# A change to a kernel

A Trainium2 kernel in Tile for eight cores. Each change is traced through the code before it is run; then its result is given, and at the end why.

## The inputs

From the reference program:

~~~python
kernel_name = 'mk_vit_tower_d1_tok_img768_r4_baa32f'
~~~

The reference program's inputs, by name, type and shape, before any split over the cores:

~~~text
x: bfloat16 [128, 3, 64, 64]
L0_tok_W: bfloat16 [192, 768]
L0_tok_b: bfloat16 [192]
L0_attn_W_attn: bfloat16 [192, 576]
L0_attn_b_attn: bfloat16 [576]
L0_attn_W_proj: bfloat16 [192, 192]
L0_attn_b_proj: bfloat16 [192]
L0_ffn_norm_scale: bfloat16 [192]
L0_ffn_gate_w: bfloat16 [16, 192]
L0_ffn_gate_b: bfloat16 [16]
L0_ffn_mlp1_w: bfloat16 [16, 768, 192]
L0_ffn_mlp1_b: bfloat16 [16, 768]
L0_ffn_mlp2_w: bfloat16 [16, 192, 384]
L0_ffn_mlp2_b: bfloat16 [16, 192]
~~~

## The kernel

This version passes the check below.

~~~python
import math
import numpy as np
import ml_dtypes
from concourse import mybir
ACT = mybir.ActivationFunctionType
ALU = mybir.AluOpType
F32 = mybir.dt.float32
BF = mybir.dt.bfloat16
AX = mybir.AxisListType
NH, HD, T, C, E = 12, 16, 16, 192, 16
EPS = 1e-5
ALPHA = 1.702
GLU_CAP = ALPHA * 7.0 / (1.0 + math.exp(-ALPHA * 7.0))
def input_shard_spec():
    ranks = ("core_a", "core_b", "hbm")
    return {
        "x": (ranks, None, None, None),
        "L0_ffn_mlp1_w": (ranks, None, None),
        "L0_ffn_mlp2_w": (ranks, None, None),
    }
def _bf16_constants():
    parts = {}
    parts["ident"] = np.eye(128, dtype=np.float32)
    sel = np.zeros((128, 128), np.float32)
    for p in range(128):
        sel[p, (p // 16) * 16:(p // 16) * 16 + 16] = 1.0
    parts["bd"] = sel
    qm = np.zeros((128, 96), np.float32)
    for p in range(96):
        qm[p, (p // 16) * 16:(p // 16) * 16 + 16] = 1.0
    parts["qm"] = qm
    cl = np.zeros((128, 96), np.float32)
    cr = np.zeros((128, 16), np.float32)
    for j in range(16):
        cl[j, j::16] = 1.0
        cr[j, j + 1:] = -1e30
    parts["cl"] = cl
    parts["cr"] = cr
    inv = 1.0 / 10000.0 ** (np.arange(0, HD, 2, dtype=np.float32) / HD)
    fr = np.arange(T, dtype=np.float32)[:, None] * inv[None, :]
    sin = np.repeat(np.sin(fr), 2, axis=-1)
    sin[:, 0::2] *= -1.0
    st = np.zeros((128, 2, 16), np.float32)
    for p in range(96):
        st[p, 0] = sin[:, p % 16] * 0.25
        st[p, 1] = sin[:, p % 16]
    parts["sin"] = st.reshape(128, 32)
    offs, cols, o = {}, [], 0
    for k, v in parts.items():
        offs[k] = (o, o + v.shape[1])
        o += v.shape[1]
        cols.append(v)
    return offs, np.concatenate(cols, axis=1).astype(ml_dtypes.bfloat16)
def _cos_table():
    inv = 1.0 / 10000.0 ** (np.arange(0, HD, 2, dtype=np.float32) / HD)
    fr = np.arange(T, dtype=np.float32)[:, None] * inv[None, :]
    cos = np.repeat(np.cos(fr), 2, axis=-1)
    ct = np.zeros((128, 2, 16), np.float32)
    for p in range(96):
        ct[p, 0] = cos[:, p % 16] * 0.25
        ct[p, 1] = cos[:, p % 16]
    return ct.reshape(128, 32).astype(np.float32)
def kernel(tc, ins, outs):
    nc = tc.nc
    out = outs[0]
    offs, cb = _bf16_constants()
    cb_d = nc.inline_tensor(cb, name="cb")
    cos_d = nc.inline_tensor(_cos_table(), name="costab")
    with (
        tc.sbuf_pool(name="const", bufs=1) as cp,
        tc.sbuf_pool(name="act", bufs=2) as ap,
        tc.sbuf_pool(name="moe", bufs=3) as mp,
        tc.psum_pool(name="pmm", bufs=4) as pm,
        tc.psum_pool(name="ptp", bufs=2) as pt,
        tc.psum_pool(name="pacc", bufs=1) as pa,
    ):
        x_sb = cp.tile([128, 3, 512], BF, name="x_sb")
        xd = ins["x"][:, :, :, :].rearrange("b c h w -> c b (h w)")
        for c in range(3):
            nc.sync.dma_start(out=x_sb[:, c, :], in_=xd[c].rearrange("b (y f) -> b y f", y=8))
        wk = cp.tile([96, 2, 768], BF, name="wk")
        nc.scalar.dma_start(out=wk[:], in_=ins["L0_tok_W"][:, :].rearrange("(k p) f -> p k f", p=96))
        cbt = cp.tile([128, cb.shape[1]], BF, name="cbt")
        nc.scalar.dma_start(out=cbt[:], in_=cb_d[:, :])
        K = {k: cbt[:, a:b] for k, (a, b) in offs.items()}
        ident = K["ident"]
        cos = cp.tile([128, 2, 16], F32, name="cos")
        nc.scalar.dma_start(out=cos[:], in_=cos_d[:, :].rearrange("p (a t) -> p a t", a=2))
        w1n = cp.tile([128, 2, 6, 192], BF, name="w1n")
        nc.sync.dma_start(out=w1n[:], in_=ins["L0_ffn_mlp1_w"][:, :, :].rearrange("j (t p) h -> p j t h", p=128))
        w2n = cp.tile([96, 2, 2, 384], BF, name="w2n")
        nc.sync.dma_start(out=w2n[:], in_=ins["L0_ffn_mlp2_w"][:, :, :].rearrange("j (k p) i -> p j k i", p=96))
        tokb = cp.tile([1, 192], BF, name="tokb")
        nc.scalar.dma_start(out=tokb[:], in_=ins["L0_tok_b"][:].rearrange("(a c) -> a c", a=1))
        wat = cp.tile([97, 2, 576], BF, name="wat")
        nc.scalar.dma_start(out=wat[0:96], in_=ins["L0_attn_W_attn"][:, :].rearrange("(k p) f -> p k f", p=96))
        nc.scalar.dma_start(out=wat[96:97, 1, :], in_=ins["L0_attn_b_attn"][:].rearrange("(a c) -> a c", a=1))
        wpr = cp.tile([97, 2, 192], BF, name="wpr")
        nc.scalar.dma_start(out=wpr[0:96], in_=ins["L0_attn_W_proj"][:, :].rearrange("(k p) f -> p k f", p=96))
        nc.scalar.dma_start(out=wpr[96:97, 1, :], in_=ins["L0_attn_b_proj"][:].rearrange("(a c) -> a c", a=1))
        gwn = cp.tile([16, 192], BF, name="gwn")
        nc.scalar.dma_start(out=gwn[:], in_=ins["L0_ffn_gate_w"][:, :])
        gT = cp.tile([97, 2, 16], BF, name="gT")
        nc.scalar.dma_start(out=gT[96:97, 1, :], in_=ins["L0_ffn_gate_b"][:].rearrange("(a c) -> a c", a=1))
        nsr = cp.tile([1, 192], BF, name="nsr")
        nc.scalar.dma_start(out=nsr[:], in_=ins["L0_ffn_norm_scale"][:].rearrange("(a c) -> a c", a=1))
        b1n = cp.tile([16, 384, 2], BF, name="b1n")
        nc.scalar.dma_start(out=b1n[:], in_=ins["L0_ffn_mlp1_b"][:, :].rearrange("e (i g) -> e i g", g=2))
        b2 = cp.tile([16, 192], BF, name="b2")
        nc.scalar.dma_start(out=b2[:], in_=ins["L0_ffn_mlp2_b"][:, :])
        ones = cp.tile([1, 128], BF, name="ones")
        nc.vector.memset(ones[:], 1.0)
        nhalf = cp.tile([128, 1], F32, name="nhalf")
        nc.vector.memset(nhalf[:], -0.5)
        xnT, yT, tT, vaug = [], [], [], []
        for u in range(2):
            for lst, nm in ((xnT, "xnT"), (yT, "yT"), (tT, "tT")):
                t_ = cp.tile([97, 2, 128], BF, name=f"{nm}{u}")
                nc.gpsimd.memset(t_[96:97, :, :], 1.0)
                lst.append(t_)
            v_ = cp.tile([128, NH, 17], BF, name=f"vaug{u}")
            nc.gpsimd.memset(v_[:, :, 16:17], 1.0)
            vaug.append(v_)
        pat = cp.tile([128, 6, 256], BF, name="pat")
        wkT = cp.tile([128, 6, 192], BF, name="wkT")
        xv = x_sb[:].rearrange("p c (r w q) -> p c w r q", r=8, w=4, q=16)
        xr = cp.tile([128, 3, 4, 128], BF, name="xr")
        for c in range(3):
            ro = xr[:, c].rearrange("p w (r q) -> p w r q", q=16)
            if c == 1:
                nc.scalar.copy(out=ro, in_=xv[:, c])
            else:
                nc.vector.tensor_copy(ro, xv[:, c])
            ps = pt.tile([128, 4, 128], BF, name="tp")
            for w in range(4):
                nc.tensor.transpose(ps[:, w, :], xr[:, c, w, :], ident)
            src = ps[:].rearrange("p w (b s) -> p s b w", s=2)
            dst = pat[:, 2 * c:2 * c + 2, :].rearrange("p s (b w) -> p s b w", w=4)
            if c == 1:
                nc.scalar.copy(out=dst, in_=src)
            else:
                nc.vector.tensor_copy(dst, src)
        wv = wk[:].rearrange("p k (s f c) -> p k s f c", s=2, c=3)
        for hf in range(2):
            ps = pm.tile([128, 3, 192], BF, name="mm")
            for m in range(3):
                c, s = divmod(3 * hf + m, 2)
                for k in range(2):
                    nc.tensor.transpose(ps[:, m, k * 96:(k + 1) * 96], wv[:, k, s, :, c], ident[0:96, 0:96])
            if hf == 0:
                nc.vector.tensor_copy(wkT[:, 3 * hf:3 * hf + 3, :], ps[:])
            else:
                nc.scalar.copy(out=wkT[:, 3 * hf:3 * hf + 3, :], in_=ps[:])
        acc = []
        for u in range(2):
            h = pa.tile([128, 192], F32, name=f"acc{u}")
            nc.tensor.matmul(h[:], ones[:], tokb[:], start=True, stop=False)
            for ch in range(6):
                nc.tensor.matmul(h[:], pat[:, ch, u * 128:(u + 1) * 128], wkT[:, ch, :], start=False, stop=(ch == 5))
            acc.append(h)
        wrot = cp.tile([97, 2, 384], BF, name="wrot")
        rv = wrot[:].rearrange("p k (i g) -> p k i g", g=2)
        av = wat[:, :, 0:384].rearrange("p k (i g) -> p k i g", g=2)
        for g in range(2):
            nc.gpsimd.tensor_copy(rv[0:96, :, :, g], av[0:96, :, :, 1 - g])
            nc.gpsimd.tensor_copy(rv[96:97, 1, :, g], av[96:97, 1, :, 1 - g])
        ps = pt.tile([96, 2, 16], BF, name="tp")
        for k in range(2):
            nc.tensor.transpose(ps[:, k, :], gwn[:, k * 96:(k + 1) * 96], ident[0:16, 0:16])
        nc.vector.tensor_copy(gT[0:96, :, :], ps[:])
        ps = pt.tile([96, 2], F32, name="tp")
        for k in range(2):
            nc.tensor.matmul(ps[:, k:k + 1], nsr[:, k * 96:(k + 1) * 96], ones[:, 0:1], start=True, stop=True)
        nsc = cp.tile([96, 2], F32, name="nsc")
        nc.vector.tensor_copy(nsc[:], ps[:])
        m1 = [cp.tile([96, 2, 768], BF, name=f"m1_{j}") for j in range(2)]
        m2 = [cp.tile([128, 3, 192], BF, name=f"m2_{j}") for j in range(2)]
        W1 = [cp.tile([97, 8, 2 * 768], BF, name=f"W1_{j}") for j in range(2)]
        W2 = [cp.tile([128, 8, 3 * 192], BF, name=f"W2_{j}") for j in range(2)]
        og = [cp.tile([128, 8, 192], BF, name=f"og{u}") for u in range(2)]
        b1v = b1n[:, :, 1]
        nc.vector.tensor_scalar(b1v, b1v, 1.0, None, op0=ALU.add)
        for j in range(2):
            nc.sync.dma_start(
                out=W1[j][96:97, :, 768:1536],
                in_=ins["L0_ffn_mlp1_b"][:, :].rearrange("(r j) c -> j r c", j=2)[j:j + 1],
            )
            vv = W1[j][96:97, :, 768:1536].rearrange("p r (i g) -> p r i g", g=2)[:, :, :, 1]
            nc.gpsimd.tensor_scalar(vv, vv, 1.0, 0.0, op0=ALU.add, op1=ALU.add)
        n_ev = 0
        for j in range(2):
            for k in range(2):
                ps = pm.tile([96, 768], BF, name="mm")
                for t in range(6):
                    nc.tensor.transpose(ps[:, t * 128:(t + 1) * 128], w1n[:, j, t, k * 96:(k + 1) * 96], ident)
                if k == 0:
                    nc.vector.tensor_copy(m1[j][:, k, :], ps[:])
                else:
                    nc.scalar.copy(out=m1[j][:, k, :], in_=ps[:])
            ps = pm.tile([128, 3, 192], BF, name="mm")
            for t in range(3):
                for k in range(2):
                    nc.tensor.transpose(ps[:, t, k * 96:(k + 1) * 96], w2n[:, j, k, t * 128:(t + 1) * 128], ident[0:96, 0:96])
            if j == 0:
                nc.scalar.copy(out=m2[j][:], in_=ps[:])
            else:
                nc.vector.tensor_copy(m2[j][:], ps[:])
        cc_cm = tc.collective(
            replica_groups=[list(range(8))],
            shared_outs=[W1[0][0:96], W2[0][:], W1[1][0:96], W2[1][:], og[0][:], og[1][:]],
            sems=6,
        )
        with cc_cm as cc:
            for j in range(2):
                inc = cc.remote_dma_broadcast_einops(
                    W1[j][0:96], m1[j][:].rearrange("p k c -> p (k c)"), remote_sem=cc.sems[2 * j], repeat="R p f -> S p R f")
                cc.wait_inc(cc.sems[2 * j], inc, acquire=[W1[j][0:96]])
                inc = cc.remote_dma_broadcast_einops(
                    W2[j][:], m2[j][:].rearrange("p t h -> p (t h)"), remote_sem=cc.sems[2 * j + 1], repeat="R p f -> S p R f")
                cc.wait_inc(cc.sems[2 * j + 1], inc, acquire=[W2[j][:]])
            def layer_stats(h, nm, post):
                st = ap.tile([128, 6], F32, name=f"st{nm}")
                nc.vector.bn_stats(st[:], h[:])
                mv = ap.tile([128, 2], F32, name=f"mv{nm}")
                nc.vector.bn_aggr(mv[:], st[:])
                return mv
            def rsq(src, mul, add, nm):
                ve = ap.tile([128, 1], F32, name=f"ve{nm}")
                nc.vector.tensor_scalar(ve[:], src, mul, add, op0=ALU.mult, op1=ALU.add)
                r = ap.tile([128, 1], F32, name=f"r{nm}")
                nc.gpsimd.tensor_tensor(r[:], ve[:], nhalf[:], op=ALU.pow)
                return r
            combT, xn2s = [], []
            combs = []
            for u in range(2):
                h = acc[u]
                mv = layer_stats(h, "a", None)
                rstd = rsq(mv[:, 1:2], 1.0, EPS, "a")
                xn = ap.tile([128, 192], BF, name="xn")
                nc.vector.tensor_scalar(xn[:], h[:], mv[:, 0:1], rstd[:], op0=ALU.subtract, op1=ALU.mult)
                ps = pt.tile([96, 2, 128], BF, name="tp")
                for k in range(2):
                    nc.tensor.transpose(ps[:, k, :], xn[:, k * 96:(k + 1) * 96], ident)
                nc.vector.tensor_copy(xnT[u][0:96], ps[:])
                X = xnT[u]
                rows = (96, 97)
                qk = pm.tile([96, 2, 2, 128], F32, name="mm")
                rt = pm.tile([96, 2, 2, 128], F32, name="mm")
                for dst, wsrc in ((rt, wrot), (qk, wat)):
                    for a in range(2):
                        for g in range(2):
                            o = a * 192 + g * 96
                            for k in range(2):
                                n = rows[k]
                                nc.tensor.matmul(dst[:, a, g, :], wsrc[0:n, k, o:o + 96], X[0:n, k, :], start=(k == 0), stop=(k == 1))
                vp = pm.tile([128, 192], F32, name="mm")
                for k in range(2):
                    n = rows[k]
                    nc.tensor.matmul(vp[:], X[0:n, k, :], wat[0:n, k, 384:576], start=(k == 0), stop=(k == 1))
                rb = ap.tile([96, 2, 2, 128], BF, name="rb")
                nc.scalar.copy(out=rb[:], in_=rt[:])
                qc = ap.tile([96, 2, 2, 128], BF, name="qc")
                g4 = lambda t_: t_.rearrange("p a g (b t) -> p a (g b) t", t=16)
                nc.vector.tensor_tensor(g4(qc[:]), g4(qk[:]), cos[0:96].unsqueeze(2).broadcast_to([96, 2, 16, 16]), op=ALU.mult)
                sin = K["sin"][0:96].rearrange("p (a t) -> p a t", a=2)
                nc.vector.tensor_tensor(g4(rb[:]), g4(rb[:]), sin.unsqueeze(2).broadcast_to([96, 2, 16, 16]), op=ALU.mult)
                nc.vector.tensor_tensor(qc[:], qc[:], rb[:], op=ALU.add)
                nc.scalar.copy(out=vaug[u][:, :, 0:16], in_=vp[:].rearrange("p (h d) -> p h d", d=16))
                qx = ap.tile([96, 16, 6, 16], BF, name="qx")
                nc.vector.tensor_tensor(
                    qx[:],
                    qc[:, 0].rearrange("p g (b t) -> p (g b) t", t=16).unsqueeze(2).broadcast_to([96, 16, 6, 16]),
                    K["qm"][0:96].rearrange("p (h t) -> p h t", t=16).unsqueeze(1).broadcast_to([96, 16, 6, 16]),
                    op=ALU.mult,
                )
                sc = pm.tile([96, 16, 16], F32, name="mm")
                nc.tensor.matmul(sc[:], K["cl"][0:16, :], K["cr"][0:16].unsqueeze(1).broadcast_to([16, 16, 16]), start=True, stop=False, skip_group_check=True)
                for g in range(2):
                    for b in range(8):
                        i = g * 8 + b
                        nc.tensor.matmul(
                            sc[:, i, :], qx[:, i].rearrange("p h t -> p (h t)"), qc[:, 1, g, b * 16:(b + 1) * 16],
                            start=False, stop=(i == 15), skip_group_check=True)
                mx = ap.tile([96, 16], F32, name="mx")
                nc.vector.tensor_reduce(mx[:], sc[:], axis=AX.X, op=ALU.max)
                sd = ap.tile([96, 16, 16], F32, name="sd")
                nc.vector.tensor_tensor(sd[:], sc[:], mx[:].unsqueeze(2).broadcast_to([96, 16, 16]), op=ALU.subtract)
                pr = ap.tile([96, 2, 128], BF, name="pr")
                nc.scalar.activation(pr[:].rearrange("p g c -> p (g c)"), sd[:].rearrange("p a b -> p (a b)"), ACT.Exp)
                pT = pt.tile([128, 2, 96], BF, name="tp")
                for g in range(2):
                    nc.tensor.transpose(pT[:, g, :], pr[:, g, :], ident[0:96, 0:96])
                pTs = ap.tile([128, 192], BF, name="pTs")
                nc.vector.tensor_copy(pTs[:], pT[:].rearrange("p g c -> p (g c)"))
                px = ap.tile([128, 12, 8, 16], BF, name="px")
                for lo, hi in ((0, 12),):
                    nc.vector.tensor_tensor(
                        px[:, lo:hi],
                        pTs[:].rearrange("p (h t) -> p h t", t=16)[:, lo:hi].unsqueeze(2).broadcast_to([128, hi - lo, 8, 16]),
                        K["bd"].rearrange("p (b t) -> p b t", t=16).unsqueeze(1).broadcast_to([128, hi - lo, 8, 16]),
                        op=ALU.mult,
                    )
                y = pm.tile([128, 12, 17], F32, name="mm")
                for hh in range(NH):
                    nc.tensor.matmul(y[:, hh, :], px[:, hh].rearrange("p b t -> p (b t)"), vaug[u][:, hh, :], start=True, stop=True)
                rs = ap.tile([128, 12, 1], F32, name="rs")
                nc.vector.reciprocal(rs[:], y[:, :, 16:17])
                yn = ap.tile([128, 12, 16], BF, name="yn")
                nc.vector.tensor_tensor(yn[:], y[:, :, 0:16], rs[:].broadcast_to([128, 12, 16]), op=ALU.mult)
                ps = pt.tile([96, 2, 128], BF, name="tp")
                for k in range(2):
                    nc.tensor.transpose(ps[:, k, :], yn[:].rearrange("p h d -> p (h d)")[:, k * 96:(k + 1) * 96], ident)
                nc.vector.tensor_copy(yT[u][0:96], ps[:])
                for k in range(2):
                    n = rows[k]
                    nc.tensor.matmul(h[:], yT[u][0:n, k, :], wpr[0:n, k, :], start=False, stop=(k == 1), skip_group_check=True)
                mv = layer_stats(h, "b", None)
                fac = rsq(mv[:, 1:2], 1.0 + EPS, EPS * EPS, "b")
                tn = ap.tile([128, 192], BF, name="tn")
                nc.vector.tensor_scalar(tn[:], h[:], mv[:, 0:1], fac[:], op0=ALU.subtract, op1=ALU.mult)
                ps = pt.tile([96, 2, 128], BF, name="tp")
                for k in range(2):
                    nc.tensor.transpose(ps[:, k, :], tn[:, k * 96:(k + 1) * 96], ident)
                nc.vector.tensor_tensor(tT[u][0:96], ps[:], nsc[:].unsqueeze(2).broadcast_to([96, 2, 128]), op=ALU.mult)
                gp = pt.tile([128, 16], F32, name="tp")
                for k in range(2):
                    n = rows[k]
                    nc.tensor.matmul(gp[:], tT[u][0:n, k, :], gT[0:n, k, :], start=(k == 0), stop=(k == 1))
                m8 = ap.tile([128, 8], F32, name="m8")
                nc.vector.max(m8[:], gp[:])
                nm = ap.tile([128, 1], F32, name="nm")
                nc.vector.tensor_scalar(nm[:], m8[:, 0:1], -1.0, None, op0=ALU.mult)
                eg = ap.tile([128, 16], F32, name="eg")
                nc.scalar.activation(eg[:], gp[:], ACT.Exp, bias=nm[:])
                em = ap.tile([128, 16], F32, name="em")
                es = ap.tile([128, 1], F32, name="es")
                nc.vector.scalar_tensor_tensor(em[:], gp[:], m8[:, 3:4], eg[:], op0=ALU.is_ge, op1=ALU.mult, accum_out=es[:])
                er = ap.tile([128, 1], F32, name="er")
                nc.vector.reciprocal(er[:], es[:])
                cb_ = ap.tile([128, 16], BF, name="comb")
                nc.vector.tensor_scalar(cb_[:], em[:], er[:], None, op0=ALU.mult)
                ps = pt.tile([16, 128], BF, name="tp")
                nc.tensor.transpose(ps[:], cb_[:], ident)
                ct = ap.tile([16, 128], BF, name="combT")
                nc.vector.tensor_copy(ct[:], ps[:])
                combT.append(ct)
                rstd2 = rsq(mv[:, 1:2], 1.0, EPS, "c")
                x2 = ap.tile([128, 192], F32, name="xn2")
                nc.vector.tensor_scalar(x2[:], h[:], mv[:, 0:1], rstd2[:], op0=ALU.subtract, op1=ALU.mult)
                xn2s.append(x2)
            order = [2 * r + j for j in range(2) for r in range(8)]
            for u in range(2):
                h = acc[u]
                nc.tensor.matmul(h[:], combT[u][:], b2[:], start=False, stop=False, skip_group_check=True)
                for n_, e in enumerate(order):
                    r, j = divmod(e, 2)
                    if n_ % 4 == 0:
                        bc = pt.tile([128, 4, 128], F32, name="tp")
                        for q in range(4):
                            nc.tensor.matmul(bc[:, q, :], ident[0:16, order[n_ + q]:order[n_ + q] + 1].broadcast_to([16, 128]), combT[u][:], start=True, stop=True)
                        bcs = mp.tile([128, 4, 128], BF, name="bcs")
                        nc.scalar.activation(bcs[:], bc[:], ACT.Copy, scale=1.0 / ALPHA)
                    w1e = W1[j][:, r, :].rearrange("p (k i g) -> p k g i", k=2, g=2)
                    gl = pm.tile([128, 3, 128], F32, name="mm")
                    ln = pm.tile([128, 3, 128], F32, name="mm")
                    for g, dst in ((0, gl), (1, ln)):
                        for t in range(3):
                            for k in range(2):
                                n = rows[k]
                                nc.tensor.matmul(dst[:, t, :], w1e[0:n, k, g, t * 128:(t + 1) * 128], tT[u][0:n, k, :], start=(k == 0), stop=(k == 1))
                    s_ = mp.tile([128, 3, 128], BF, name="s")
                    nc.scalar.activation(s_[:], gl[:], ACT.Silu, scale=ALPHA)
                    l_ = mp.tile([128, 3, 128], BF, name="l")
                    nc.vector.tensor_scalar(l_[:], ln[:], -6.0, 8.0, op0=ALU.max, op1=ALU.min)
                    l2 = mp.tile([128, 3, 128], BF, name="l2")
                    nc.gpsimd.tensor_tensor(l2[:], l_[:], bcs[:, n_ % 4].unsqueeze(1).broadcast_to([128, 3, 128]), op=ALU.mult)
                    s2 = mp.tile([128, 3, 128], BF, name="s2")
                    nc.vector.tensor_scalar(s2[:], s_[:], GLU_CAP, None, op0=ALU.min)
                    a_ = mp.tile([128, 3, 128], BF, name="a")
                    nc.vector.tensor_tensor(a_[:], s2[:], l2[:], op=ALU.mult)
                    w2e = W2[j][:, r, :].rearrange("p (t h) -> p t h", t=3)
                    for t in range(3):
                        nc.tensor.matmul(h[:], a_[:, t, :], w2e[:, t, :], start=False, stop=(t == 2 and n_ == 15), skip_group_check=True)
                ob = ap.tile([128, 192], BF, name="ob")
                nc.vector.tensor_tensor(ob[:], h[:], xn2s[u][:], op=ALU.add)
                inc = cc.remote_dma_broadcast_einops(og[u][:], ob[:], remote_sem=cc.sems[4 + u], repeat="R p f -> S p R f")
                cc.wait_inc(cc.sems[4 + u], inc, acquire=[og[u][:]])
                nc.sync.dma_start(
                    out=out[:, :, :].rearrange("(r u b) n c -> u (b n) r c", r=8, u=2)[u],
                    in_=og[u][:],
                )
~~~

## The check

Each version is built for the chip and then run in the instruction-level simulator with its race detector on. The run must end, and the outputs must be finite and agree with the reference within bounds. A version can fail by a data race, a semaphore race, a deadlock, NaN or inf, wrong values, a read of memory that it has not written, or a refusal by the build. The simulator fills memory that was never written with NaN and refuses most reads of bytes that still belong to an earlier tile. Tile gives a tile its slot at its first write; tiles of one tag take their slots in the order in which the code first writes them, while other ready work may be reordered; a deadlock over slots is found when the kernel is built.

## Change 1, to the kernel above

~~~diff
--- before.py
+++ after.py
@@ -50,7 +50,9 @@
         offs[k] = (o, o + v.shape[1])
         o += v.shape[1]
         cols.append(v)
-    return offs, np.concatenate(cols, axis=1).astype(ml_dtypes.bfloat16)
+    cos = _cos_table().view(ml_dtypes.bfloat16)
+    offs["cos"] = (o, o + cos.shape[1])
+    return offs, np.concatenate([np.concatenate(cols, axis=1).astype(ml_dtypes.bfloat16), cos], axis=1)
 def _cos_table():
     inv = 1.0 / 10000.0 ** (np.arange(0, HD, 2, dtype=np.float32) / HD)
     fr = np.arange(T, dtype=np.float32)[:, None] * inv[None, :]
@@ -65,7 +67,7 @@
     out = outs[0]
     offs, cb = _bf16_constants()
     cb_d = nc.inline_tensor(cb, name="cb")
-    cos_d = nc.inline_tensor(_cos_table(), name="costab")
+    one_d = nc.inline_tensor(np.tile(np.array([0.0, 1.0], np.float32), 8 * 384).reshape(1, 8, 768).astype(ml_dtypes.bfloat16), name="oned")
     with (
         tc.sbuf_pool(name="const", bufs=1) as cp,
         tc.sbuf_pool(name="act", bufs=2) as ap,
@@ -76,38 +78,45 @@
     ):
         x_sb = cp.tile([128, 3, 512], BF, name="x_sb")
         xd = ins["x"][:, :, :, :].rearrange("b c h w -> c b (h w)")
+        cbt = cp.tile([128, cb.shape[1]], BF, name="cbt")
+        nc.scalar.dma_start(out=cbt[:], in_=cb_d[:, :])
         for c in range(3):
             nc.sync.dma_start(out=x_sb[:, c, :], in_=xd[c].rearrange("b (y f) -> b y f", y=8))
         wk = cp.tile([96, 2, 768], BF, name="wk")
         nc.scalar.dma_start(out=wk[:], in_=ins["L0_tok_W"][:, :].rearrange("(k p) f -> p k f", p=96))
-        cbt = cp.tile([128, cb.shape[1]], BF, name="cbt")
-        nc.scalar.dma_start(out=cbt[:], in_=cb_d[:, :])
         K = {k: cbt[:, a:b] for k, (a, b) in offs.items()}
         ident = K["ident"]
-        cos = cp.tile([128, 2, 16], F32, name="cos")
-        nc.scalar.dma_start(out=cos[:], in_=cos_d[:, :].rearrange("p (a t) -> p a t", a=2))
+        cos = K["cos"].bitcast(F32).rearrange("p (a t) -> p a t", a=2)
+        row = lambda name: ins[name][:].rearrange("(a c) -> a c", a=1)
+        tokb = cp.tile([1, 192], BF, name="tokb")
+        nc.scalar.dma_start(out=tokb[:], in_=row("L0_tok_b"))
         w1n = cp.tile([128, 2, 6, 192], BF, name="w1n")
-        nc.sync.dma_start(out=w1n[:], in_=ins["L0_ffn_mlp1_w"][:, :, :].rearrange("j (t p) h -> p j t h", p=128))
+        for j in range(2):
+            nc.sync.dma_start(out=w1n[:, j], in_=ins["L0_ffn_mlp1_w"][j].rearrange("(t p) h -> p t h", p=128))
         w2n = cp.tile([96, 2, 2, 384], BF, name="w2n")
         nc.sync.dma_start(out=w2n[:], in_=ins["L0_ffn_mlp2_w"][:, :, :].rearrange("j (k p) i -> p j k i", p=96))
-        tokb = cp.tile([1, 192], BF, name="tokb")
-        nc.scalar.dma_start(out=tokb[:], in_=ins["L0_tok_b"][:].rearrange("(a c) -> a c", a=1))
         wat = cp.tile([97, 2, 576], BF, name="wat")
         nc.scalar.dma_start(out=wat[0:96], in_=ins["L0_attn_W_attn"][:, :].rearrange("(k p) f -> p k f", p=96))
-        nc.scalar.dma_start(out=wat[96:97, 1, :], in_=ins["L0_attn_b_attn"][:].rearrange("(a c) -> a c", a=1))
+        nc.sync.dma_start(out=wat[96:97, 1, :], in_=row("L0_attn_b_attn"))
         wpr = cp.tile([97, 2, 192], BF, name="wpr")
-        nc.scalar.dma_start(out=wpr[0:96], in_=ins["L0_attn_W_proj"][:, :].rearrange("(k p) f -> p k f", p=96))
-        nc.scalar.dma_start(out=wpr[96:97, 1, :], in_=ins["L0_attn_b_proj"][:].rearrange("(a c) -> a c", a=1))
         gwn = cp.tile([16, 192], BF, name="gwn")
-        nc.scalar.dma_start(out=gwn[:], in_=ins["L0_ffn_gate_w"][:, :])
+        nc.sync.dma_start(out=gwn[:], in_=ins["L0_ffn_gate_w"][:, :])
+        nsr = cp.tile([1, 192], BF, name="nsr")
+        nc.sync.dma_start(out=nsr[:], in_=row("L0_ffn_norm_scale"))
         gT = cp.tile([97, 2, 16], BF, name="gT")
-        nc.scalar.dma_start(out=gT[96:97, 1, :], in_=ins["L0_ffn_gate_b"][:].rearrange("(a c) -> a c", a=1))
-        nsr = cp.tile([1, 192], BF, name="nsr")
-        nc.scalar.dma_start(out=nsr[:], in_=ins["L0_ffn_norm_scale"][:].rearrange("(a c) -> a c", a=1))
-        b1n = cp.tile([16, 384, 2], BF, name="b1n")
-        nc.scalar.dma_start(out=b1n[:], in_=ins["L0_ffn_mlp1_b"][:, :].rearrange("e (i g) -> e i g", g=2))
+        W1 = [cp.tile([97, 8, 2 * 768], BF, name=f"W1_{j}") for j in range(2)]
+        W2 = [cp.tile([128, 8, 3 * 192], BF, name=f"W2_{j}") for j in range(2)]
+        nc.sync.dma_start(out=wpr[0:96], in_=ins["L0_attn_W_proj"][:, :].rearrange("(k p) f -> p k f", p=96))
+        nc.sync.dma_start(out=wpr[96:97, 1, :], in_=row("L0_attn_b_proj"))
+        nc.sync.dma_start(out=gT[96:97, 1, :], in_=row("L0_ffn_gate_b"))
         b2 = cp.tile([16, 192], BF, name="b2")
-        nc.scalar.dma_start(out=b2[:], in_=ins["L0_ffn_mlp2_b"][:, :])
+        nc.sync.dma_start(out=b2[:], in_=ins["L0_ffn_mlp2_b"][:, :])
+        for j in range(2):
+            nc.sync.dma_start(
+                out=W1[j][96:97, :, 768:1536],
+                in_=ins["L0_ffn_mlp1_b"][:, :].rearrange("(r j) c -> j r c", j=2)[j:j + 1],
+            )
+            nc.sync.dma_start(out=W1[j][96:97, :, 0:768], in_=one_d[:, :, :])
         ones = cp.tile([1, 128], BF, name="ones")
         nc.vector.memset(ones[:], 1.0)
         nhalf = cp.tile([128, 1], F32, name="nhalf")
@@ -175,19 +184,7 @@
         nc.vector.tensor_copy(nsc[:], ps[:])
         m1 = [cp.tile([96, 2, 768], BF, name=f"m1_{j}") for j in range(2)]
         m2 = [cp.tile([128, 3, 192], BF, name=f"m2_{j}") for j in range(2)]
-        W1 = [cp.tile([97, 8, 2 * 768], BF, name=f"W1_{j}") for j in range(2)]
-        W2 = [cp.tile([128, 8, 3 * 192], BF, name=f"W2_{j}") for j in range(2)]
         og = [cp.tile([128, 8, 192], BF, name=f"og{u}") for u in range(2)]
-        b1v = b1n[:, :, 1]
-        nc.vector.tensor_scalar(b1v, b1v, 1.0, None, op0=ALU.add)
-        for j in range(2):
-            nc.sync.dma_start(
-                out=W1[j][96:97, :, 768:1536],
-                in_=ins["L0_ffn_mlp1_b"][:, :].rearrange("(r j) c -> j r c", j=2)[j:j + 1],
-            )
-            vv = W1[j][96:97, :, 768:1536].rearrange("p r (i g) -> p r i g", g=2)[:, :, :, 1]
-            nc.gpsimd.tensor_scalar(vv, vv, 1.0, 0.0, op0=ALU.add, op1=ALU.add)
-        n_ev = 0
         for j in range(2):
             for k in range(2):
                 ps = pm.tile([96, 768], BF, name="mm")
@@ -366,7 +363,7 @@
                     for g, dst in ((0, gl), (1, ln)):
                         for t in range(3):
                             for k in range(2):
-                                n = rows[k]
+                                n = 97
                                 nc.tensor.matmul(dst[:, t, :], w1e[0:n, k, g, t * 128:(t + 1) * 128], tT[u][0:n, k, :], start=(k == 0), stop=(k == 1))
                     s_ = mp.tile([128, 3, 128], BF, name="s")
                     nc.scalar.activation(s_[:], gl[:], ACT.Silu, scale=ALPHA)
~~~

### Trace

1. The diff, hunk by hunk.
 - `_bf16_constants`: the f32 cos table is viewed as bf16, named `offs["cos"]` and appended to the constant block.
 - `cos_d` goes. `one_d` is added, a [1, 8, 768] bf16 pattern of 0, 1.
 - Loads: `cbt` comes first on scalar. The `cos` tile becomes a bitcast slice of `cbt`. `row` is a lambda, `w1n` loads in two DMAs, and `tokb` moves up. `wpr`, `gwn`, `nsr`, `gT`, `b2` and the `wat` bias row move to sync. `b1n` goes.
 - `W1`, `W2` are created earlier. Row 96 gets its bias DMA there, and a new DMA writes row 96 columns 0:768.
 - The `b1v` add, the two gpsimd adds on `vv` and `n_ev` go.
 - Expert loop: `n = rows[k]` becomes `n = 97`.

2. Constant block. Widths are ident 128, bd 128, qm 96, cl 96, cr 16, sin 32, so o = 496. `_cos_table()` returns contiguous (128, 32) float32, and its bf16 view is (128, 64). Hence `offs["cos"] = (496, 560)`. Both concatenated arrays are bf16 with 128 rows, so the result is (128, 560) and no cast touches the cos bits. `_cos_table` is defined below its caller but is called only when `kernel` runs, by which time the name exists. `cbt` takes `cb.shape[1]` = 560, so its load matches.

3. The bitcast: `K["cos"].bitcast(F32).rearrange("p (a t) -> p a t", a=2)`. Sixty-four bf16 become 32 f32, viewed as [128, 2, 16]. The slice starts 992 bytes into the row, and 992 / 4 = 248 exactly. A row of 1120 bytes is 280 f32. The Trainium skill's SBUF page requires an operand to start at a multiple of its element size; 992 meets that on an aligned tile start. The only read is `cos[0:96].unsqueeze(2).broadcast_to([96, 2, 16, 16])`, whose shape is as before. The other operand, `qk`, is in PSUM, so one PSUM tensor input remains.

4. Could the bits of cos change, or count as NaN, in transit? The load is bf16 to bf16, so nothing is cast. The low halves of f32 cosines are arbitrary 16-bit patterns, and one may look like a bf16 NaN or inf. No compute instruction reads columns 496:560 as bf16: `ident`, `bd`, `qm`, `cl`, `cr` and `sin` all end at 496 or below. VectorE reads them only as f32, where every value is a finite cosine or zero. Whether the simulator inspects DMA payloads for finiteness is not printed; a small doubt stays.

5. `one_d`: tiling [0, 1] 8·384 = 3072 times gives 6144 elements, and 8·768 = 6144. The reshape fits, and 0 and 1 are exact in bf16. Element c of each r is 0 for even c and 1 for odd c. The destination `W1[j][96:97, :, 0:768]` has shape [1, 8, 768], equal to the source. The bias DMA writes columns 768:1536, so the two destinations are disjoint.

6. Is the +1 on the linear half preserved? Before, row 96 of the k=1 half held bias, with +1 at odd columns through `vv`. Now that half holds raw bias and the k=0 half holds 0, 1, 0, 1. `w1e` is rearranged "p (k i g) -> p k g i" with k=2, g=2, so k=0 covers columns 0:768 and g is column parity. For g=0, k=0 row 96 contributes 0 × 1. For g=1 it contributes 1 × 1. Then k=1 row 96 contributes the raw bias. So gl = xW + b and ln = xW + b + 1, as before. The bounds -6.0 and 8.0 still match the shifted form. bf16 no longer rounds b + 1, so the sum is slightly more exact.

7. The moving side, `tT[u][0:n, k, :]` with n = 97 and k = 0, newly reads row 96 of the k=0 half. Who writes it? `nc.gpsimd.memset(t_[96:97, :, :], 1.0)` covers both k values for `tT0` and `tT1`. The later `tT[u][0:96]` write stops short of row 96. Those bytes are 1.0 at every trip.

8. Expert loop trips. At n_=0, e=0, so r=0, j=0: `W1[0][0:97, 0, ...]`, k=0, g=0, t=0 takes 128 columns at step 2 of 0:768. At n_=8, e=1, r=0, j=1. At n_=15, e=15, r=7, j=1 and the slice stays inside `W1[1]`'s eighth row block. Both k matmuls use 97 contraction rows from partition 0, and 97 ≤ 128. `start=(k == 0)` and `stop=(k == 1)` are untouched, and `gl`, `ln` remain 384 f32 = 1536 bytes, inside one bank.

9. Does the peer broadcast touch row 96? `shared_outs` and the broadcast name `W1[j][0:96]` and acquire exactly that. Row 96 is written only by the two local sync DMAs per j. Tile tracks writes to the tile, so the matmul gets waits on both DMAs. With `vv` gone, the gpsimd read-modify-write between bias DMA and matmul disappears; the matmul depends on the DMA directly.

10. Removed names. `b1n` was read only by `b1v`, and `b1v` by nobody else. `n_ev` has no use. `cos_d` served only the removed load. `rows` remains defined in the earlier u loop and is still used there. `row` is a separate name and shadows nothing.

11. Moved loads. `gwn`, `nsr`, `b2`, `wpr`, `gT` row 96 and `wat` row 96 keep their destinations and shapes; only the queue differs, and each reader still follows in program order. `wat` row 96 at k=1 is copied to `wrot` by gpsimd after both DMAs in code, so Tile orders it. k=0 reads of `wat`, `wrot`, `wpr`, `gT` keep `rows[0]` = 96, so their unwritten row 96 at k=0 stays unread. `w1n[:, j]` is [128, 6, 192] and its source `[j]` rearranged is the same.

12. Space and slots. `cp` has bufs=1 with distinct names, so moving `W1`, `W2` claims no shared slot. Per partition, `b1n` frees 1536 bytes and `cos` 128, while `cbt` grows 128. No pool of rotating tags changes order, and no PSUM tile is added. Each core runs the same code, so the shared tiles sit at equal places on every core.

13. Weighing. The riskiest new access is the k=0 matmul over 97 rows. On the weight side, the `one_d` DMA over all eight r and all 768 columns closes it; on the moving side, the two-half memset does. The algebra of the moved +1 agrees, and the bitcast is aligned. The remaining doubt is the cos bits carried in a bf16 tensor. The forecast is a pass.

Verdict before the run: it passes the check (chance of passing: 88 in 100).

### Result

The version produced NaN or inf.

~~~text
concourse.bass_interp.WorkerFailure: Worker process crashed during simulation: 1 (exit code 1), 3 (exit code 1), 4 (exit code 1), 5 (exit code 1), 6 (exit code 1), 7 (exit code 1), 8 (exit code 1)
Worker 1 raised bass_rust.NonfiniteError: cb has 408 nan elements, 0.5691964285714285%
(The other workers' errors are in this exception's `raised`, and on stderr.)
~~~

## Trying a fix

Step 4 raised this possibility and left it as a small doubt. Worker 1 reports 408 NaN in `cb`: 408 / (128 · 560) is the printed 0.569 percent. The inline tensor needs a type in which every word is finite: float32, whose high halves are finite bf16 constants or the cosines' own.

~~~diff
--- before.py
+++ after.py
@@ -67,5 +67,5 @@
     out = outs[0]
     offs, cb = _bf16_constants()
-    cb_d = nc.inline_tensor(cb, name="cb")
+    cb_d = nc.inline_tensor(cb.view(np.float32), name="cb")
     one_d = nc.inline_tensor(np.tile(np.array([0.0, 1.0], np.float32), 8 * 384).reshape(1, 8, 768).astype(ml_dtypes.bfloat16), name="oned")
     with (
@@ -80,5 +80,5 @@
         xd = ins["x"][:, :, :, :].rearrange("b c h w -> c b (h w)")
         cbt = cp.tile([128, cb.shape[1]], BF, name="cbt")
-        nc.scalar.dma_start(out=cbt[:], in_=cb_d[:, :])
+        nc.scalar.dma_start(out=cbt[:].bitcast(F32), in_=cb_d[:, :])
         for c in range(3):
             nc.sync.dma_start(out=x_sb[:, c, :], in_=xd[c].rearrange("b (y f) -> b y f", y=8))
~~~

The 560 bf16 columns become 280 float32 words, and every section boundary is even, so both sides of the load are [128, 280] and no cast occurs. Each word is finite. The merged block keeps its bytes, and compute still reads bf16 constants and float32 cosines. The new risk is a check that goes by the type of tile `cbt` instead of the access, or a later fault that the early stop hid. Both look less likely than a pass. Chance of passing: 85 in 100.

The patched version passed the check.

The run confirms that the load through float32 words passes. It also passes with `cbt` still declared bf16 over the same bytes, so the risk named in the forecast did not come about. The patched version was not run on a chip. The bytes and every compute read stay as they were, so the patch only quiets the check. It gives up no overlap and no part of the change.

## Why change 1 failed

The load reads the inline tensor under the type in which it is declared, bf16, so its halves are judged as bf16. Just below 1 an f32 is 1 − k·2⁻²⁴, and for k from 1 to 127 its low half is a bf16 NaN. A quarter of such a value has the same low half, so the scaled cosines in `ct[p, 0]` count too. Before the change the cosines had their own float32 tensor.

Only the checker objects, and a chip's load would carry the same bytes: the load has equal dtypes, and the Trainium skill's DMA page gives memcpy as the default operation.

The trace in hindsight. Step 4 reached the place and let it go. It rested on no compute instruction reading columns 496:560 as bf16, and left whether payloads are inspected as "a small doubt". It weighed the risk as if finiteness were judged only at the type of the compute read.

It also called the low halves "arbitrary 16-bit patterns". They are not: `_cos_table` has many cosines of tiny angles, so low halves near 0xFFFF are certain. Evaluating `np.cos` at t = 1 and the smallest frequency, about 0.000316, gives 0x3F7FFFFF at once. Together with the dtype of `cb`, that shows definite NaNs in a tensor that the check wants finite. The doubt deserved most of the weight in step 13.

The arithmetic of the bitcast, the +1 fold and the row-96 writers in steps 2, 3 and 5 to 8 holds; the patched version keeps those parts.

To carry over. When f32 data is packed by a view into an inline tensor declared bf16, evaluate the actual halves as bf16: a low half whose eight bf16 exponent bits are all ones is a NaN or an inf, whatever the f32 value. Values just below 1 or just below 0.25 are examples here, and this simulator rejected the tensor for its NaN halves. A float32 view of the whole block, loaded through a bitcast of the bf16 tile, carried the same bytes and passed.
